# A change to a kernel

A Trainium2 kernel in raw Bass. Each change is traced through the code before it is run; then its result is given, and at the end why.

## The inputs

From the reference program:

~~~python
kernel_name = 'mk_decoder_preln_d1_seqx_r8_90e990'
~~~

The reference program's inputs, by name, type and shape:

~~~text
x: float32 [1, 1024, 128]
ctx_1024: float32 [1, 6404, 128]
L0_attn_down_w: float32 [128, 64]
L0_attn_down_b: float32 [64]
L0_attn_up_w: float32 [64, 128]
L0_attn_up_b: float32 [128]
L0_attn_norm1_w: float32 [64]
L0_attn_norm2_w: float32 [128]
L0_attn_qkv1_w: float32 [32, 96]
L0_attn_qkv1_b: float32 [96]
L0_attn_proj1_w: float32 [32, 32]
L0_attn_proj1_b: float32 [32]
L0_attn_rpb1: float32 [19, 8]
L0_attn_qkv2_w: float32 [32, 96]
L0_attn_qkv2_b: float32 [96]
L0_attn_proj2_w: float32 [32, 32]
L0_attn_proj2_b: float32 [32]
L0_attn_rpb2: float32 [39, 8]
L0_attn_ffn_w1: float32 [128, 256]
L0_attn_ffn_b1: float32 [256]
L0_attn_ffn_w2: float32 [256, 128]
L0_attn_ffn_b2: float32 [128]
L0_xattn_Wq: float32 [128, 128]
L0_ffn_router_w: float32 [128, 8]
L0_ffn_router_b: float32 [8]
L0_ffn_sw1: float32 [128, 256]
L0_ffn_sb1: float32 [256]
L0_ffn_sw2: float32 [256, 128]
L0_ffn_sb2: float32 [128]
L0_ffn_rw1: float32 [8, 128, 256]
L0_ffn_rb1: float32 [8, 256]
L0_ffn_rw2: float32 [8, 256, 128]
L0_ffn_rb2: float32 [8, 128]
~~~

## The kernel

This version passes the check below. Parts that the changes do not touch are left out, as marked.

~~~python
from contextlib import ExitStack
import concourse.bass as bass
from concourse import mybir
F32 = mybir.dt.float32
BF16 = mybir.dt.bfloat16
ALU = mybir.AluOpType
ACT = mybir.ActivationFunctionType
AX = mybir.AxisListType
P = 128
T = 1024
D = 128
NT = T // P
HALVES = 2
TH = NT // HALVES
CH = T // HALVES
DI = 64
C = DI // 2
HD = 4
HID = 256
NC = HID // P
# ... lines 21 to 24 left out
BRANCHES = (dict(w=10, groups=2, windows=(52, 51)), dict(w=20, groups=4, windows=(27, 25)))
# ... lines 26 to 34 left out
V_N2, V_B1, V_UPB, V_PB, V_N1, V_EB1 = 0, 1, 3, 4, 5, 7
NV = V_EB1 + EX * NC
R_DB, R_B2, R_RB = 0, DI, DI + D
NR = R_RB + E
def spread(ap, axis, n):
    ap = ap.unsqueeze(axis)
    shape = list(ap.shape)
    shape[axis] = n
    return ap.broadcast_to(shape)
def decoder_layer(nc, x, x_t, ctx_t, wq, wq_t, down_w, centre, identity, causal, up_w, proj_t, qkv_w,
                  bias10, bias20, fold, ffn_w1, ffn_w2, router_w, tri, cols, rows, moe_w1, moe_w2, moe_b2, out):
    with ExitStack() as stack:
        def sb(name, shape, dt=F32):
            return stack.enter_context(nc.sbuf_tensor(name, shape, dt))
        def sem(name):
            return stack.enter_context(nc.semaphore(name))
        ps = stack.enter_context(nc.psum_tensor("ps", [P, 8, 512], F32))
# ... lines 52 to 54 left out
        wq_sb = sb("wq_sb", [P, D])
# ... lines 56 to 58 left out
        ident = sb("ident", [P, P])
        causal_sb = sb("causal_sb", [P, P])
        up_sb = sb("up_sb", [C, 2, D])
        upb_sb = sb("upb_sb", [DI, D])
        projT_sb = sb("projT_sb", [C, 2, P])
# ... lines 64 to 69 left out
        cols_sb = sb("cols_sb", [P, NV])
# ... lines 71 to 74 left out
        elems = [b["w"] * b["nh"] * b["w"] for b in BRANCHES]
        relb = [[sb(f"relb{b['w']}_{h}", [P, n]) for h in range(2)] for b, n in zip(BRANCHES, elems)]
# ... lines 77 to 80 left out
        pu = [sb(f"pu{b['w']}", [P, 4, D]) for b in BRANCHES]
        out_bias = sb("out_bias", [P, 1])
        st = sb("st", [P, NT, 6])
        mv = sb("mv", [P, NT, 2])
        rstd0 = sb("rstd0", [P, NT])
        xn = sb("xn", [P, NT, D])
        xs = sb("xs", [P, NT, D])
        xi = sb("xi", [P, NT, DI])
        xi2 = sb("xi2", [P, NT, DI])
        ss = sb("ss", [P, NT])
# ... lines 91 to 100 stand in the diff
        xp = [sb(f"xp_{h}", [P, TH, D]) for h in range(2)]
        sq = [sb(f"sq_{h}", [P, TH, D]) for h in range(2)]
# ... lines 103 to 105 left out
        ffn_hid = [sb(f"ffn_hid_{h}", [P, NC, CH]) for h in range(2)]
# ... lines 107 to 113 left out
        kT = sb("kT", [P, T])
        gT = sb("gT", [P, T])
        v_sb = sb("v_sb", [P, NT, D])
        pr = sb("pr", [P, 2, T])
        prT = sb("prT", [P, 2, T])
# ... lines 119 to 125 stand in the diff
        lsum = [sb(f"lsum_{h}", [P, TH]) for h in range(2)]
        gt = [sb(f"gt_{h}", [P, TH, E * E]) for h in range(2)]
        eq = [sb(f"eq_{h}", [P, TH, E * E]) for h in range(2)]
# ... lines 129 to 134 stand in the diff
        ld_vec = sem("ld_vec")
        ld_proj = sem("ld_proj")
        ld_ctx = sem("ld_ctx")
        ld_qkvw = sem("ld_qkvw")
        ld_bias = sem("ld_bias")
# ... lines 140 to 146 left out
        win_clear = sem("win_clear")
        casts = sem("casts")
        relb_ready = sem("relb_ready")
        setup_ps = sem("setup_ps")
        downc_ready = sem("downc_ready")
        pu_ready = sem("pu_ready")
        out_bias_ready = sem("out_bias_ready")
# ... lines 154 to 160 left out
        xn_ready = sem("xn_ready")
        win_ps = [sem("win10_ps"), sem("win20_ps")]
# ... lines 163 to 168 stand in the diff
        ot_ps = [sem("ot10_ps"), sem("ot20_ps")]
        ot_ready = [sem("ot10_ready"), sem("ot20_ready")]
# ... lines 171 to 182 left out
        ffn_h_ready = sem("ffn_h_ready")
# ... lines 184 to 191 left out
        k_ready = sem("k_ready")
        g_ps = sem("g_ps")
        g_ready = sem("g_ready")
        v_ps = sem("v_ps")
        v_ready = sem("v_ready")
# ... lines 197 to 206 left out
        xf_ready = sem("xf_ready")
# ... lines 208 to 216 left out
        acc_start = sem("acc_start")
        moe_h_ps = sem("moe_h_ps")
        moe_h_ready = sem("moe_h_ready")
        moe_ps = sem("moe_ps")
        moe_taken = sem("moe_taken")
# ... lines 222 to 227 stand in the diff
            if t < 4:
                return [("act" if t % 2 else "dve", 0, t + 1)]
            return [("dve", 0, 4), ("act", 4, t + 1)]
        def pT_count(t, engine):
            return sum(e == engine for u in range(t + 1) for e, _, _ in pT_parts(u))
# ... lines 233 to 239 left out
        def _(sp):
            sp.dma_start(xT_sb[:], x_t).then_inc(ld_xT, 16)
            sp.dma_start(rows_sb[:], rows.partition_broadcast(P)).then_inc(ld_vec, 16)
            sp.dma_start(cols_sb[:], cols).then_inc(ld_vec, 16)
            sp.dma_start(ident[:], identity).then_inc(ld_vec, 16)
# ... lines 245 to 247 left out
            sp.dma_start(wq_sb[:], wq).then_inc(ld_ctx, 16)
            sp.dma_start(projT_sb[:], proj_t).then_inc(ld_proj, 16)
            sp.dma_start(up_sb[:], up_w.rearrange("(b c) n -> c b n", b=2)).then_inc(ld_proj, 16)
            sp.dma_start(upb_sb[:], up_w).then_inc(ld_proj, 16)
            sp.dma_start(relb[1][1][:], bias20).then_inc(ld_bias, 16)
            sp.dma_start(relb[0][1][:], bias10).then_inc(ld_bias, 16)
# ... lines 254 to 263 left out
            for h in range(HALVES):
                for t in range(TH):
                    sp.wait_ge(moe_taken, (h * EX + EX - 1) * TH + t + 1)
                    sp.dma_start(out_v[:, h * TH + t, :], acc[:, h * TH + t, :]).then_inc(stored, 16)
            sp.wait_ge(stored, 16 * NT)
        @block.gpsimd
        def _(pool):
            steps = [0]
            def step(ins):
                steps[0] += 1
                ins.then_inc(pool_step, 1)
            def settle():
                pool.wait_ge(pool_step, steps[0])
# ... lines 277 to 290 left out
            for b in (1, 0):
# ... lines 292 to 295 left out
                for g in range(br["groups"]):
                    p = g * br["slots"]
                    v = relb[b][0][p:p + 1, :].rearrange("p (i h j) -> p i h j", i=w, h=br["nh"])
                    pool.tensor_scalar_add(v[:, 0:s, :, s:w], v[:, 0:s, :, s:w], -100.0).then_inc(relb_ready, 1)
                    parts += 1
                    pool.wait_ge(relb_ready, parts)
                    pool.tensor_scalar_add(v[:, s:w, :, 0:s], v[:, s:w, :, 0:s], -100.0).then_inc(relb_ready, 1)
                    parts += 1
                    pool.wait_ge(relb_ready, parts)
# ... lines 305 to 310 left out
            pool.tensor_copy(ident16[:], ident[:]).then_inc(casts, 1)
            pool.tensor_copy(causal16[:], causal_sb[:]).then_inc(casts, 1)
            for h in range(HALVES):
# ... lines 314 to 318 left out
                pool.tensor_tensor(xs[:, hs, :], xs[:, hs, :],
                                   spread(rows_sb[:, R_B2:R_B2 + D], 1, TH), ALU.add).then_inc(xs_ready, 1)
# ... lines 321 to 324 left out
        def window_part(b, h):
            a, z = BRANCHES[b]["first"]
            cut = BRANCHES[b]["windows"][0] * BRANCHES[b]["w"] - a
            src = ps[0:C, 2 + 2 * b:4 + 2 * b, :].rearrange("p a n -> p (a n)")
            if h == 0:
                return winT[b][0:C, a:a + cut], src[:, 0:cut]
            return winT[b][0:C, XCOLS + z + cut:XCOLS + z + T], src[:, cut:T]
        @block.scalar
        def _(act):
            act.dma_start(down_sb[:], down_w).then_inc(ld_down, 16)
            act.dma_start(centre_sb[:], centre).then_inc(ld_down, 16)
            act.dma_start(x_sb[:], x.rearrange("o (t p) d -> (o p) t d", p=P)).then_inc(ld_x, 16)
# ... lines 337 to 345 stand in the diff
            window_cols(1, 1)
            window_cols(0, 0)
            window_cols(0, 1)
            def qkv_copy(b, h):
                br = BRANCHES[b]
                act.wait_ge(qkv_ps[b], h + 1)
                src = ps[:, qkv_bank(b, h), 0:br["w"] * br["cols"]].rearrange("p (i n) -> p i n", i=br["w"])
                act.activation(qkv[b][h][:], src, ACT.Copy).then_inc(qkv_act[b], 1)
            qkv_copy(1, 0)
            qkv_copy(0, 0)
            act.wait_ge(k_ps, 1)
            act.activation(kT[:].rearrange("p (a n) -> p a n", a=2), ps[:, 6:8, :], ACT.Copy).then_inc(k_ready, 1)
            act.wait_ge(setup_ps, 2)
            act.wait_ge(cleared, 2)
            for b in range(2):
                for g in range(4):
                    r = slice(32 * g, 32 * g + 32)
# ... lines 363 to 376 stand in the diff
                act.activation(sc[b][:], sc[b][:], ACT.Exp).then_inc(exp_ready[b], 1)
            def ot_copy(b, h):
                act.wait_ge(ot_ps[b], h + 1)
                if h:
                    act.wait_ge(xc_ps[b], h)
                act.activation(ot[b][:], ps[:, bank(h, 1 - b), 0:ot[b].shape[1]], ACT.Copy).then_inc(ot_ready[b], 1)
            def xc20_copy(h):
# ... lines 384 to 387 left out
                for a in range(2):
                    src = ps[:, bank(h, 2 + a), :].rearrange("p (i c s) -> p i c s", i=2, s=br["slots"])
                    src = src[:, :, 0:br["chunks"], 0:n]
                    dst = xcT[:, at:at + n * br["w"]].rearrange("p (s c i) -> p i c s", c=br["chunks"], i=4)
                    act.activation(dst[:, 2 * a:2 * a + 2], src, ACT.Identity,
                                   bias=out_bias[:, 0:1]).then_inc(xc20_ready, 1)
            def hT_copy(h):
                act.wait_ge(hT_ps, h + 1)
                act.activation(hT[h][:], ps[:, bank(h, 3), :], ACT.Copy,
                               scale=cols_sb[:, V_N2:V_N2 + 1]).then_inc(hT_ready, 1)
            def ffn_gelu(h):
                for c in range(NC):
                    act.wait_ge(ffn_h_ps, h * NC + c + 1)
                    act.activation(ffn_hid[h][:, c, :], ps[:, bank(h, c), :], ACT.Gelu,
                                   bias=cols_sb[:, V_B1 + c:V_B1 + c + 1]).then_inc(ffn_h_ready, 1)
            def xlT_copy(h):
                act.wait_ge(xlT_ps, h + 1)
                act.activation(xlT[h][:], ps[:, bank(h, 3), :], ACT.Copy).then_inc(xlT_ready, 1)
            def softmax(t):
                act.wait_ge(max_ready, t + 1)
                if t >= 2:
                    act.wait_ge(pT_ps, parts_before(t - 1))
                n = P * (t + 1)
                act.activation(pr[:, t % 2, 0:n], score_banks(t)[:, 0:n], ACT.Exp, bias=nmx[:, t:t + 1],
                               accum_out=den[:, t:t + 1]).then_inc(p_ready, 1)
            def pT_copy(t):
                for n, (engine, a, z) in enumerate(pT_parts(t)):
                    if engine == "act":
                        act.wait_ge(pT_ps, parts_before(t) + n + 1)
                        if t >= 2:
                            act.wait_ge(pv_ps, t - 1)
                        act.activation(prT[:, t % 2, a * P:z * P], ps[:, bank(t // TH, 2), 0:(z - a) * P],
                                       ACT.Copy).then_inc(pT_act, 1)
            def xfT_copy(h):
                act.wait_ge(xfT_ps, h + 1)
                act.activation(xfT[h][:], ps[:, bank(h, 2), :], ACT.Copy).then_inc(xfT_ready, 1)
# ... lines 424 to 426 left out
            def wT_copy(h):
                act.wait_ge(wT_ps, h + 1)
                act.activation(wT[h][:], ps[0:EX, bank(h, 2), :], ACT.Copy).then_inc(wT_ready, 1)
            def moe_gelu(h, e):
                k = h * EX + e
                for c in range(NC):
                    act.wait_ge(moe_h_ps, k * NC + c + 1)
                    if k >= 2:
                        act.wait_ge(moe_ps, k - 1)
# ... lines 436 to 452 stand in the diff
            pT_copy(1)
# ... lines 454 to 486 stand in the diff
            for e in range(EX):
                moe_gelu(1, e)
        @block.vector
        def _(dve):
            steps = [0]
            def step(ins):
                steps[0] += 1
                ins.then_inc(dve_step, 1)
            def settle():
                dve.wait_ge(dve_step, steps[0])
            for b in (1, 0):
# ... lines 498 to 501 left out
                dve.memset(winT[b][0:C, XCOLS + z + T:2 * XCOLS], 0.0).then_inc(win_clear, 1)
                dve.memset(winT[b][C:C + 1, :], 1.0).then_inc(win_clear, 1)
# ... lines 504 to 512 left out
            dve.tensor_tensor(xi[:], ps[:, 1, :].rearrange("p (t n) -> p t n", t=NT),
                              spread(rstd0[:], 2, DI), ALU.mult).then_inc(xi_taken, 1)
# ... lines 515 to 518 left out
            settle()
            dve.tensor_reduce(ss[:], xi2[:], AX.X, ALU.add).then_inc(ss_ready, 1)
            dve.wait_ge(stats0, NT)
            for t in range(NT):
                step(dve.tensor_scalar(xn[:, t, :], x_sb[:, t, :], mv[:, t, 0:1], rstd0[:, t:t + 1],
                                       ALU.subtract, ALU.mult))
# ... lines 525 to 531 stand in the diff
            def heads(ap, nh, d):
                return ap.rearrange("p i (h d) -> p i h d", d=HD)[:, :, :, d]
# ... lines 534 to 581 stand in the diff
                    dve.wait_ge(ot_ps[b], h)
# ... lines 583 to 589 stand in the diff
                br = BRANCHES[0]
                dve.wait_ge(xc_ps[0], h + 1)
# ... lines 592 to 594 left out
                for a in range(2):
                    chunks = br["chunks"] - a
                    src = ps[:, bank(h, a), :].rearrange("p (i c s) -> p i c s", i=2, s=br["slots"])
                    dst = xcT[:, at:at + (n + 1) * br["w"]]
                    for i in range(2):
                        j = 2 * a + i
                        d = dst[:, j:j + n * br["w"]].rearrange("p (s k) -> p k s", k=br["w"])[:, 0:4 * chunks - 3:4, :]
                        dve.tensor_tensor(d, src[:, i, 0:chunks, 0:n], d, ALU.add).then_inc(xc_ready, 1)
            def xp_squares(h):
                hs = slice(h * TH, (h + 1) * TH)
                dve.wait_ge(xc_tok_ps, h + 1)
                dve.tensor_tensor(xp[h][:], ps[:, bank(h, 2), :].rearrange("p (t d) -> p t d", t=TH), xn[:, hs, :],
                                  ALU.add).then_inc(xp_ready, 1)
                dve.wait_ge(xp_ready, h + 1)
                step(dve.tensor_tensor(sq[h][:], xp[h][:], xp[h][:], ALU.mult))
                settle()
                dve.tensor_reduce(ss2[h][:], sq[h][:], AX.X, ALU.add).then_inc(ss2_ready, 1)
            def xp_norm(h):
                dve.wait_ge(rstd2_ready, h + 1)
                dve.tensor_tensor(sq[h][:], xp[h][:], spread(rstd2[h][:], 2, D), ALU.mult).then_inc(h_ready, 1)
# ... lines 615 to 620 left out
            def layernorm(src, h, stats, rstd_ready, ready):
                dve.wait_ge(stats, TH * (h + 1))
                dve.wait_ge(rstd_ready, h + 1)
                for t in range(TH):
                    dve.tensor_scalar(xl[h][:, t, :], src[:, t, :], mv2[h][:, t, 0:1], rstd3[h][:, t:t + 1],
                                      ALU.subtract, ALU.mult).then_inc(ready, 1)
            def x1_moments(h):
                dve.wait_ge(ffn_ps, h + 1)
                dve.wait_ge(xs_ready, h + 1)
                dve.tensor_tensor(x1[h][:], ps[:, bank(h, 2), :].rearrange("p (t d) -> p t d", t=TH),
                                  xs[:, h * TH:(h + 1) * TH, :], ALU.add).then_inc(x1_ready, 1)
                dve.wait_ge(x1_ready, h + 1)
                moments(x1[h], h, stats2)
            def x1_norm(h):
                layernorm(x1[h], h, stats2, rstd3_ready, xl_ready)
            def row_max(t):
                dve.wait_ge(s_ps, t + 1)
                dve.tensor_reduce(nmx[:, t:t + 1], score_banks(t)[:, 0:P * (t + 1)], AX.X, ALU.max,
                                  negate=True).then_inc(max_ready, 1)
            def pT_copy(t):
                for n, (engine, a, z) in enumerate(pT_parts(t)):
                    if engine == "dve":
                        dve.wait_ge(pT_ps, parts_before(t) + n + 1)
                        if t >= 2:
                            dve.wait_ge(pv_ps, t - 1)
                        dve.tensor_copy(prT[:, t % 2, a * P:z * P],
                                        ps[:, bank(t // TH, 2), 0:(z - a) * P]).then_inc(pT_dve, 1)
            def x2_tile(t):
                h = t // TH
                dve.wait_ge(p_ready, t + 1)
                step(dve.reciprocal(rden[:, t:t + 1], den[:, t:t + 1]))
                settle()
                dve.wait_ge(pv_ps, t + 1)
                dve.scalar_tensor_tensor(x2[h][:, t % TH, :], ps[:, bank(h, 3), 0:D], rden[:, t:t + 1],
                                         x1[h][:, t % TH, :], ALU.mult, ALU.add).then_inc(x2_ready, 1)
# ... lines 656 to 660 left out
            def router_logits(h):
# ... lines 662 to 667 left out
                dve.tensor_tensor(lg[h][:], lg[h][:], spread(lmx[h][:], 2, E), ALU.subtract).then_inc(lg_ready, 1)
            def router(h):
# ... lines 670 to 681 left out
                settle()
                step(dve.tensor_tensor(gt[h][:], gt[h][:], eq[h][:], ALU.add))
                settle()
                step(dve.tensor_reduce(eq[h][:, :, 0:E], gt[h][:].rearrange("p t (e f) -> p t e f", e=E), AX.X, ALU.add))
                settle()
                dve.scalar_tensor_tensor(wts[h][:, :, 0:E], eq[h][:, :, 0:E], 2.0, lg[h][:], ALU.is_lt, ALU.mult)\
# ... lines 688 to 695 stand in the diff
                    dve.wait_ge(wts_ready, h + 1)
                    dve.wait_ge(acc_start, h + 1)
# ... lines 698 to 700 left out
                for t in range(TH):
                    g = h * TH + t
# ... lines 703 to 771 stand in the diff
            router(1)
            acc_begin(1)
            for e in range(EX):
                moe_add(1, e)
        @block.tensor
        def _(pe):
            def mm(dst, lhs, rhs, start=True, stop=True):
                return pe.matmul(dst, lhs, rhs, start=start, stop=stop)
            pe.wait_ge(ld_down, 32)
            mm(ps[:, 7, 0:DI], centre_sb[:], down_sb[:]).then_inc(setup_ps, 1)
# ... lines 782 to 795 left out
            def qkv_rows(b, h):
                br = BRANCHES[b]
                pe.wait_ge(win_ready[b], h + 1)
# ... lines 799 to 801 left out
                for i in range(br["w"]):
                    for g in range(br["groups"]):
                        last = mm(ps[g * s:(g + 1) * s, qkv_bank(b, h), i * n:(i + 1) * n], cols[:, i, :],
                                  qkvw_sb[:, b, g * n:(g + 1) * n])
                last.then_inc(qkv_ps[b], 1)
            pe.wait_ge(xin_ready, 1)
            pe.wait_ge(ld_vec, 48)
# ... lines 809 to 815 stand in the diff
            pe.wait_ge(ld_proj, 48)
            pe.wait_ge(win_ready[0], 2)
            for b in range(2):
# ... lines 819 to 842 stand in the diff
                    last = mm(ps[:, bank(h, 1 - b), c * s:(c + 1) * s],
                              ox[b][:, 4 * c:4 * c + 4, :].rearrange("p i c -> p (i c)"), fold_ap)
                last.then_inc(ot_ps[b], 1)
            def out_project(b, h):
                br = BRANCHES[b]
                s, n = br["slots"], br["chunks"]
                pe.wait_ge(ot_ready[b], h + 1)
                if b == 1:
# ... lines 851 to 858 stand in the diff
                    last = mm(ps[:, at + i // 2, (i % 2) * 256:(i % 2) * 256 + cols], pu[b][:, i, :], ot[b][:, 0:cols])
                last.then_inc(xc_ps[b], 1)
            def to_tokens(h):
                pe.wait_ge(xc_ready, 4 * (h + 1))
                pe.wait_ge(xc20_ready, 2 * (h + 1))
                for t in range(TH):
                    at = MARGIN + (h * TH + t) * P
                    last = pe.transpose(ps[:, bank(h, 2), t * P:(t + 1) * P], xcT[:, at:at + P], ident[:])
                last.then_inc(xc_tok_ps, 1)
            def h_columns(h):
                pe.wait_ge(h_ready, h + 1)
                for t in range(TH):
                    last = pe.transpose(ps[:, bank(h, 3), t * P:(t + 1) * P], sq[h][:, t, :], ident[:])
                last.then_inc(hT_ps, 1)
            def ffn_hidden(h):
                pe.wait_ge(hT_ready, h + 1)
                for c in range(NC):
                    mm(ps[:, bank(h, c), :], ffn_w1_sb[:, c * P:(c + 1) * P], hT[h][:]).then_inc(ffn_h_ps, 1)
            def ffn_output(h):
                pe.wait_ge(xp_ready, h + 1)
                pe.wait_ge(ffn_h_ready, NC * (h + 1))
                for t in range(TH):
                    for c in range(NC):
                        last = mm(ps[:, bank(h, 2), t * D:(t + 1) * D], ffn_hid[h][:, c, t * P:(t + 1) * P],
                                  ffn_w2_sb[:, c, :], start=(c == 0), stop=(c == NC - 1))
                last.then_inc(ffn_ps, 1)
            def xl_columns(h):
                pe.wait_ge(xl_ready, TH * (h + 1))
                for t in range(TH):
                    last = pe.transpose(ps[:, bank(h, 3), t * P:(t + 1) * P], xl[h][:, t, :], ident[:])
                last.then_inc(xlT_ps, 1)
            def scores(t):
                h = t // TH
                if t % TH == 0:
# ... lines 893 to 899 stand in the diff
                    pe.wait_ge(p_ready, t - back + 1)
                q = xlT[h][:, (t % TH) * P:(t % TH + 1) * P]
                for a in range(t // 4 + 1):
                    n = min(512, P * (t + 1) - a * 512)
                    dst = score_banks(t)[:, a * 512:a * 512 + n]
# ... lines 905 to 915 left out
            def p_columns(t, n):
# ... lines 917 to 921 left out
                for k in range(a, z):
                    last = pe.transpose(ps[:, bank(t // TH, 2), (k - a) * P:(k - a + 1) * P],
                                        pr[:, t % 2, k * P:(k + 1) * P], ident[:])
# ... lines 925 to 932 stand in the diff
                    last = mm(ps[:, bank(t // TH, 3), 0:D], prT[:, t % 2, k * P:(k + 1) * P], v_sb[:, k, :],
                              start=(k == 0), stop=(k == t))
                last.then_inc(pv_ps, 1)
            def xf_columns(h):
                pe.wait_ge(xf_ready, TH * (h + 1))
# ... lines 938 to 957 left out
            def hidden(h, e):
                k = h * EX + e
                if k == 0:
                    pe.wait_ge(ld_moe, 48)
                    pe.wait_ge(p_ready, TH)
                for c in range(NC):
                    if k:
                        pe.wait_ge(moe_h_ready, NC * (k - 1) + c + 1)
                    mm(ps[:, c, :], moe_w1_sb[:, e, c * P:(c + 1) * P], xfT[h][:]).then_inc(moe_h_ps, 1)
            def output(h, e):
                k = h * EX + e
                pe.wait_ge(moe_h_ready, NC * (k + 1))
                if k == 0:
                    pe.wait_ge(wT_ready, 1)
                elif k == 1:
                    pe.wait_ge(acc_start, 1)
                else:
                    pe.wait_ge(moe_taken, TH * (k - 1))
                for t in range(TH):
                    for c in range(NC):
# ... lines 978 to 1045 stand in the diff
            weight_rows(1)
            expert_bias(1)
            for e in range(EX):
                if e + 1 < EX:
                    hidden(1, e + 1)
# ... lines 1051 to 1112 left out
~~~

## The check

Each version is built for the chip and then run in the instruction-level simulator with its race detector on. The run must end, and the outputs must be finite and agree with the reference within bounds. A version can fail by a data race, a semaphore race, a deadlock, NaN or inf, wrong values, a read of memory that it has not written, or a refusal by the build. The simulator fills memory that was never written with NaN and refuses most reads of bytes that still belong to an earlier tile.

## Change 1, to the kernel above

~~~diff
--- before.py
+++ after.py
@@ -91,10 +91,11 @@
         rstd1 = sb("rstd1", [P, NT])
         winT = [sb(f"winT{b['w']}", [C + 1, HALVES * XCOLS]) for b in BRANCHES]
         qkv = [[sb(f"qkv{b['w']}_{h}", [P, b["w"], b["cols"]]) for h in range(2)] for b in BRANCHES]
-        prod = sb("prod", [P, HD, elems[1]])
+        prod = [sb(f"prod{b['w']}", [P, HD, n]) for b, n in zip(BRANCHES, elems)]
+        half_ident = sb("half_ident", [P, P])
         sc = [sb(f"sc{b['w']}", [P, n]) for b, n in zip(BRANCHES, elems)]
         stat = [sb(f"stat{b['w']}", [P, 3, b["w"] * b["nh"]]) for b in BRANCHES]
-        ou = [sb(f"ou{b['w']}", [P, HD, b["w"] * b["nh"]]) for b in BRANCHES]
+        ou = sb("ou", [P, HD, BRANCHES[0]["w"] * BRANCHES[0]["nh"]])
         ox = [sb(f"ox{b['w']}", [P, 4 * b["chunks"], C]) for b in BRANCHES]
         ot = [sb(f"ot{b['w']}", [P, b["chunks"] * b["slots"]]) for b in BRANCHES]
         xcT = sb("xcT", [P, 1100])
@@ -119,7 +120,6 @@
         nmx = sb("nmx", [P, NT])
         den = sb("den", [P, NT])
         rden = sb("rden", [P, NT])
-        x2 = [sb(f"x2_{h}", [P, TH, D]) for h in range(2)]
         xfT = [sb(f"xfT_{h}", [P, CH]) for h in range(2)]
         lg = [sb(f"lg_{h}", [P, TH, E]) for h in range(2)]
         lmx = [sb(f"lmx_{h}", [P, TH]) for h in range(2)]
@@ -129,6 +129,7 @@
         wts = [sb(f"wts_{h}", [P, TH, EX]) for h in range(2)]
         wT = [sb(f"wT_{h}", [EX, CH]) for h in range(2)]
         acc = sb("acc", [P, NT, D])
+        x2 = [acc[:, h * TH:(h + 1) * TH, :] for h in range(2)]
         ld_down = sem("ld_down")
         ld_xT = sem("ld_xT")
         ld_x = sem("ld_x")
@@ -163,6 +164,11 @@
         win_ready = [sem("win10_ready"), sem("win20_ready")]
         qkv_ps = [sem("qkv10_ps"), sem("qkv20_ps")]
         qkv_act = [sem("qkv10_act"), sem("qkv20_act")]
+        half_ready = sem("half_ready")
+        qk_ready = [sem("qk10_ready"), sem("qk20_ready")]
+        qk_ps = [sem("qk10_ps"), sem("qk20_ps")]
+        wv_ready = [sem("wv10_ready"), sem("wv20_ready")]
+        wv_ps = [sem("wv10_ps"), sem("wv20_ps")]
         sc_ready = [sem("sc10_ready"), sem("sc20_ready")]
         exp_ready = [sem("exp10_ready"), sem("exp20_ready")]
         ox_ready = [sem("ox10_ready"), sem("ox20_ready")]
@@ -222,6 +228,18 @@
         block = stack.enter_context(nc.Block())
         def qkv_bank(b, h):
             return 4 * h + 1 - b
+        def window_sum(b, h):
+            if b == 0:
+                return ps[:, 4 * h + 1:4 * h + 2, 0:400]
+            return ps[:, 4 * h:4 * h + 4:3, 0:400]
+        def window_out(b, h):
+            return ps[:, 4 * h + 1 - b, 0:HD * BRANCHES[b]["w"] * BRANCHES[b]["nh"]]
+        def qk_parts(h):
+            return 2 if h == 0 else HD
+        def values_on_pe(b, h):
+            return b == 1 or h == 1
+        def wv_before(b, h):
+            return sum(values_on_pe(b, u) for u in range(h + 1))
         def bank(h, n):
             return 4 * h + n
         def pT_parts(t):
@@ -337,9 +355,10 @@
             act.wait_ge(setup_ps, 1)
             act.activation(downc[:], ps[:, 7, 0:DI], ACT.Copy).then_inc(downc_ready, 1)
             act.wait_ge(ld_vec, 48)
+            act.activation(half_ident[:], ident[:], ACT.Copy, scale=0.5).then_inc(half_ready, 1)
             def window_cols(b, h):
                 act.wait_ge(win_ps[b], 1)
-                act.wait_ge(win_clear, 5)
+                act.wait_ge(win_clear, 4)
                 dst, src = window_part(b, h)
                 act.activation(dst, src, ACT.Copy, scale=cols_sb[0:C, V_N1 + b:V_N1 + b + 1]).then_inc(win_ready[b], 1)
             act.wait_ge(win_ready[1], 1)
@@ -363,14 +382,13 @@
                     act.activation(pu[b][r, g, :], ps[r, 2, 128 * b:128 + 128 * b], ACT.Copy).then_inc(pu_ready, 1)
             act.activation(out_bias[:], ps[:, 2, 256:257], ACT.Identity,
                            bias=cols_sb[:, V_UPB:V_UPB + 1]).then_inc(out_bias_ready, 1)
-            qkv_copy(1, 1)
-            qkv_copy(0, 1)
-            act.wait_ge(g_ps, 1)
-            act.activation(gT[:].rearrange("p (a n) -> p a n", a=2), ps[:, 6:8, :], ACT.Copy,
-                           scale=float(D) ** -0.5).then_inc(g_ready, 1)
+            def g_copy():
+                act.wait_ge(g_ps, 1)
+                act.activation(gT[:].rearrange("p (a n) -> p a n", a=2), ps[:, 0:2, :], ACT.Copy,
+                               scale=float(D) ** -0.5).then_inc(g_ready, 1)
             def v_copy():
                 act.wait_ge(v_ps, 1)
-                act.activation(v_sb[:].rearrange("p (a t) d -> p a (t d)", a=2), ps[:, 6:8, :],
+                act.activation(v_sb[:].rearrange("p (a t) d -> p a (t d)", a=2), ps[:, 0:2, :],
                                ACT.Copy).then_inc(v_ready, 1)
             def window_exp(b, h):
                 act.wait_ge(sc_ready[b], h + 1)
@@ -436,17 +454,21 @@
                     i = V_EB1 + e * NC + c
                     act.activation(hid[:, k % 2, c, :], ps[:, c, :], ACT.Gelu,
                                    bias=cols_sb[:, i:i + 1]).then_inc(moe_h_ready, 1)
+            qkv_copy(0, 1)
             window_exp(1, 0)
-            v_copy()
             window_exp(0, 0)
+            qkv_copy(1, 1)
             ot_copy(1, 0)
             xc20_copy(0)
             ot_copy(0, 0)
+            window_exp(0, 1)
             hT_copy(0)
             ffn_gelu(0)
+            g_copy()
+            v_copy()
             xlT_copy(0)
+            window_exp(1, 1)
             softmax(0)
-            window_exp(1, 1)
             softmax(1)
             pT_copy(0)
             softmax(2)
@@ -454,33 +476,32 @@
             softmax(3)
             pT_copy(2)
             pT_copy(3)
-            window_exp(0, 1)
+            ot_copy(1, 1)
+            xc20_copy(1)
+            ot_copy(0, 1)
             xfT_copy(0)
             router_exp(0)
             wT_copy(0)
             moe_gelu(0, 0)
-            ot_copy(1, 1)
             moe_gelu(0, 1)
-            xc20_copy(1)
-            ot_copy(0, 1)
+            hT_copy(1)
             moe_gelu(0, 2)
+            ffn_gelu(1)
             moe_gelu(0, 3)
-            hT_copy(1)
             moe_gelu(0, 4)
-            ffn_gelu(1)
+            xlT_copy(1)
             moe_gelu(0, 5)
+            softmax(4)
+            softmax(5)
+            pT_copy(4)
             moe_gelu(0, 6)
-            xlT_copy(1)
-            softmax(4)
-            moe_gelu(0, 7)
-            pT_copy(4)
-            softmax(5)
-            moe_gelu(0, 8)
             pT_copy(5)
             softmax(6)
             pT_copy(6)
+            moe_gelu(0, 7)
             softmax(7)
             pT_copy(7)
+            moe_gelu(0, 8)
             xfT_copy(1)
             router_exp(1)
             wT_copy(1)
@@ -525,7 +546,6 @@
             dve.wait_ge(rstd1_ready, 1)
             dve.tensor_tensor(xi2[:], xi[:], spread(rstd1[:], 2, DI), ALU.mult).then_inc(xin_ready, 1)
             dve.wait_ge(win_clear, 4)
-            dve.memset(winT[0][0:C, 0:1], 0.0).then_inc(win_clear, 1)
             dve.wait_ge(win_ps[1], 1)
             dst, src = window_part(1, 0)
             dve.tensor_scalar(dst, src, cols_sb[0:C, V_N1 + 1:V_N1 + 2], None, ALU.mult).then_inc(win_ready[1], 1)
@@ -534,48 +554,57 @@
             SHAPE = "p (i h j) -> p i h j"
             def window_products(b, h):
                 br = BRANCHES[b]
-                w, nh, n = br["w"], br["nh"], elems[b]
+                w, nh = br["w"], br["nh"]
                 dve.wait_ge(qkv_act[b], h + 1)
+                if h and values_on_pe(b, h - 1):
+                    dve.wait_ge(wv_ps[b], wv_before(b, h - 1))
                 t = qkv[b][h]
                 for d in range(HD):
                     q = heads(t[:, :, 0:HD * nh], nh, d)
                     k = heads(t[:, :, HD * nh:2 * HD * nh], nh, d).rearrange("p j h -> p h j")
-                    step(dve.tensor_tensor(prod[:, d, 0:n].rearrange(SHAPE, i=w, h=nh),
-                                           spread(q, 3, w), spread(k, 1, w), ALU.mult))
+                    product = dve.tensor_tensor(prod[b][:, d, :].rearrange(SHAPE, i=w, h=nh),
+                                                spread(q, 3, w), spread(k, 1, w), ALU.mult)
+                    if qk_parts(h) == HD:
+                        product.then_inc(qk_ready[b], 1)
+                        continue
+                    step(product)
+                    if d % 2:
+                        settle()
+                        dve.tensor_tensor(prod[b][:, d - 1, :], prod[b][:, d - 1, :], prod[b][:, d, :],
+                                          ALU.add).then_inc(qk_ready[b], 1)
             def window_scores(b, h):
-                w, n = BRANCHES[b]["w"], elems[b]
-                settle()
-                step(dve.tensor_tensor(prod[:, 0:2, 0:n], prod[:, 0:2, 0:n], prod[:, 2:4, 0:n], ALU.add))
-                settle()
-                step(dve.tensor_tensor(prod[:, 0, 0:n], prod[:, 0, 0:n], prod[:, 1, 0:n], ALU.add))
-                settle()
-                if h == 0:
-                    dve.wait_ge(relb_ready, 8 if b else 12)
-                step(dve.scalar_tensor_tensor(sc[b][:], prod[:, 0, 0:n], float(HD) ** -0.5, relb[b][h][:],
-                                              ALU.mult, ALU.add))
-                settle()
-                rows3 = sc[b][:].rearrange("p (r j) -> p r j", j=w)
-                step(dve.tensor_reduce(stat[b][:, 0, :], rows3, AX.X, ALU.max))
-                settle()
-                dve.tensor_tensor(rows3, rows3, spread(stat[b][:, 0, :], 2, w), ALU.subtract).then_inc(sc_ready[b], 1)
+                w = BRANCHES[b]["w"]
+                dve.wait_ge(qk_ps[b], h + 1)
+                scores = window_sum(b, h).rearrange("p a (r j) -> p a r j", j=w)
+                rows4 = sc[b][:].rearrange("p (a r j) -> p a r j", a=b + 1, j=w)
+                top = stat[b][:, 0, :].rearrange("p (a r) -> p a r", a=b + 1)
+                step(dve.tensor_reduce(top, scores, AX.X, ALU.max))
+                settle()
+                dve.tensor_tensor(rows4, scores, spread(top, 3, w), ALU.subtract).then_inc(sc_ready[b], 1)
             def window_weighted(b, h):
                 br = BRANCHES[b]
-                w, nh, n = br["w"], br["nh"], elems[b]
+                w, nh = br["w"], br["nh"]
                 dve.wait_ge(exp_ready[b], h + 1)
                 rows3 = sc[b][:].rearrange("p (r j) -> p r j", j=w)
-                step(dve.tensor_reduce(stat[b][:, 1, :], rows3, AX.X, ALU.add))
-                settle()
-                step(dve.reciprocal(stat[b][:, 2, :], stat[b][:, 1, :]))
                 t = qkv[b][h]
                 for d in range(HD):
                     v = heads(t[:, :, 2 * HD * nh:3 * HD * nh], nh, d).rearrange("p j h -> p h j")
-                    step(dve.tensor_tensor(prod[:, d, 0:n].rearrange(SHAPE, i=w, h=nh),
-                                           sc[b][:].rearrange(SHAPE, i=w, h=nh), spread(v, 1, w), ALU.mult))
+                    dve.tensor_tensor(prod[b][:, d, :].rearrange(SHAPE, i=w, h=nh),
+                                      sc[b][:].rearrange(SHAPE, i=w, h=nh), spread(v, 1, w),
+                                      ALU.mult).then_inc(wv_ready[b], 1)
+                step(dve.tensor_reduce(stat[b][:, 1, :], rows3, AX.X, ALU.add))
+                settle()
+                step(dve.reciprocal(stat[b][:, 2, :], stat[b][:, 1, :]))
             def window_values(b, h):
                 br = BRANCHES[b]
-                w, nh, n = br["w"], br["nh"], elems[b]
-                settle()
-                step(dve.tensor_reduce(ou[b][:], prod[:, :, 0:n].rearrange("p d (r j) -> p d r j", j=w), AX.X, ALU.add))
+                w, nh = br["w"], br["nh"]
+                if values_on_pe(b, h):
+                    dve.wait_ge(wv_ps[b], wv_before(b, h))
+                    values = window_out(b, h).rearrange("p (d r) -> p d r", d=HD)
+                else:
+                    dve.wait_ge(wv_ready[b], HD * (h + 1))
+                    step(dve.tensor_reduce(ou[:], prod[b][:].rearrange("p d (r j) -> p d r j", j=w), AX.X, ALU.add))
+                    values = ou[:]
                 settle()
                 dve.wait_ge(cleared, 4)
                 if h:
@@ -583,7 +612,7 @@
                 for g in range(br["groups"]):
                     r = slice(g * br["slots"], (g + 1) * br["slots"])
                     dst = ox[b][r, 0:w, g * HD * nh:(g + 1) * HD * nh].rearrange("p i (h d) -> p d i h", d=HD)
-                    src = ou[b][r, :, :].rearrange("p d (i h) -> p d i h", h=nh)
+                    src = values[r].rearrange("p d (i h) -> p d i h", h=nh)
                     rec = spread(stat[b][r, 2, :].rearrange("p (i h) -> p i h", h=nh), 1, HD)
                     dve.tensor_tensor(dst, src, rec, ALU.mult).then_inc(ox_ready[b], 1)
             def xc_add(h):
@@ -688,8 +717,8 @@
                    .then_inc(wts_ready, 1)
             def acc_begin(h):
                 dve.wait_ge(b2_ps, h + 1)
-                dve.tensor_tensor(acc[:, h * TH:(h + 1) * TH, :], ps[:, bank(h, 3), :].rearrange("p (t d) -> p t d", t=TH),
-                                  x2[h][:], ALU.add).then_inc(acc_start, 1)
+                dve.wait_ge(xf_ready, TH * (h + 1))
+                dve.tensor_tensor(x2[h], ps[:, bank(h, 3), :].rearrange("p (t d) -> p t d", t=TH), x2[h], ALU.add).then_inc(acc_start, 1)
             def moe_add(h, e):
                 k = h * EX + e
                 if e == 0:
@@ -703,69 +732,69 @@
                     dve.scalar_tensor_tensor(acc[:, g, :], ps[:, 2 + k % 2, t * D:(t + 1) * D], wts[h][:, t, e:e + 1],
                                              acc[:, g, :], ALU.mult, ALU.add).then_inc(moe_taken, 1)
             window_products(1, 0)
+            window_products(0, 0)
             window_scores(1, 0)
-            window_products(0, 0)
+            window_weighted(1, 0)
             window_scores(0, 0)
-            window_weighted(1, 0)
-            window_values(1, 0)
             window_weighted(0, 0)
             window_values(0, 0)
+            window_values(1, 0)
+            window_products(0, 1)
             window_products(1, 1)
             xc_add(0)
             xp_squares(0)
+            window_scores(0, 1)
             xp_norm(0)
+            window_weighted(0, 1)
+            x1_moments(0)
             window_scores(1, 1)
-            x1_moments(0)
             x1_norm(0)
-            window_products(0, 1)
+            window_weighted(1, 1)
             row_max(0)
             row_max(1)
             pT_copy(0)
             x2_tile(0)
             row_max(2)
-            window_scores(0, 1)
+            window_values(0, 1)
             pT_copy(1)
             x2_tile(1)
             row_max(3)
             pT_copy(2)
             x2_tile(2)
+            window_values(1, 1)
             pT_copy(3)
             x2_tile(3)
             x2_moments(0)
             x2_norm(0)
-            window_weighted(1, 1)
+            xc_add(1)
             router_logits(0)
             router(0)
-            window_values(1, 1)
-            window_weighted(0, 1)
+            xp_squares(1)
             acc_begin(0)
-            window_values(0, 1)
             moe_add(0, 0)
+            xp_norm(1)
             moe_add(0, 1)
-            xc_add(1)
-            xp_squares(1)
-            xp_norm(1)
+            x1_moments(1)
             moe_add(0, 2)
+            x1_norm(1)
             moe_add(0, 3)
+            row_max(4)
             moe_add(0, 4)
-            x1_moments(1)
-            x1_norm(1)
-            moe_add(0, 5)
-            row_max(4)
-            moe_add(0, 6)
             pT_copy(4)
             x2_tile(4)
             row_max(5)
-            moe_add(0, 7)
+            moe_add(0, 5)
             pT_copy(5)
             x2_tile(5)
             row_max(6)
-            moe_add(0, 8)
             pT_copy(6)
+            moe_add(0, 6)
             x2_tile(6)
             row_max(7)
             pT_copy(7)
+            moe_add(0, 7)
             x2_tile(7)
+            moe_add(0, 8)
             x2_moments(1)
             x2_norm(1)
             router_logits(1)
@@ -809,7 +838,7 @@
             channels(1)
             channels(0)
             pe.wait_ge(ld_qkvw, 16)
-            pe.wait_ge(win_clear, 5)
+            pe.wait_ge(win_clear, 4)
             qkv_rows(1, 0)
             pe.wait_ge(xi_taken, 1)
             qkv_rows(0, 0)
@@ -819,24 +848,54 @@
                 mm(ps[:, 2, 128 * b:128 + 128 * b], projT_sb[:, b, :], up_sb[:, b, :])
             mm(ps[:, 2, 256:257], upb_sb[:], cols_sb[0:DI, V_PB:V_PB + 1]).then_inc(setup_ps, 1)
             pe.wait_ge(win_ready[1], 2)
-            qkv_rows(1, 1)
-            qkv_rows(0, 1)
-            pe.wait_ge(k_ready, 1)
-            for a in range(2):
-                last = mm(ps[:, 6 + a, :], wq_sb[:], kT[:, a * 512:(a + 1) * 512])
-            last.then_inc(g_ps, 1)
-            pe.wait_ge(g_ready, 1)
-            for t in range(NT):
-                last = pe.transpose(ps[:, 6 + t // 4, (t % 4) * P:(t % 4 + 1) * P], kT[:, t * P:(t + 1) * P], ident[:])
-            last.then_inc(v_ps, 1)
+            def qk_sum(b, h, n):
+                banks = window_sum(b, h)
+                if n == 0:
+                    pe.wait_ge(qkv_act[b], h + 1)
+                    if b == 1 and h == 0:
+                        pe.wait_ge(win_ready[0], 2)
+                        pe.wait_ge(half_ready, 1)
+                    if b == 1 and h == 1:
+                        pe.wait_ge(k_ready, 1)
+                pe.wait_ge(qk_ready[b], sum(qk_parts(u) for u in range(h)) + n + 1)
+                src = prod[b][:, n * HD // qk_parts(h), :]
+                for a in range(b + 1):
+                    last = mm(banks[:, a, :], half_ident[:], src[:, 400 * a:400 * a + 400],
+                              start=(n == 0), stop=(n == qk_parts(h) - 1))
+                if n == qk_parts(h) - 1:
+                    last.then_inc(qk_ps[b], 1)
+                if n == 0:
+                    if h == 0:
+                        pe.wait_ge(relb_ready, 8 if b else 12)
+                    else:
+                        pe.wait_ge(ld_bias, 32)
+                    for a in range(b + 1):
+                        mm(banks[:, a, :], ident[:], relb[b][h][:, 400 * a:400 * a + 400], start=False, stop=False)
+            def value_sum(b, h, d):
+                w = BRANCHES[b]["w"]
+                n = w * BRANCHES[b]["nh"]
+                pe.wait_ge(wv_ready[b], HD * h + d + 2)
+                src = prod[b][:, d:d + 2, :].rearrange("p d (r j) -> p d r j", j=w)
+                dst = window_out(b, h)[:, d * n:(d + 2) * n].rearrange("p (d r) -> p d r", d=2)
+                for j in range(w):
+                    last = mm(dst, ident[:], src[:, :, :, j], start=(j == 0), stop=(j == w - 1))
+                if d + 2 == HD:
+                    last.then_inc(wv_ps[b], 1)
+            def scores_side():
+                pe.wait_ge(ffn_h_ready, NC)
+                for a in range(2):
+                    last = mm(ps[:, a, :], wq_sb[:], kT[:, a * 512:(a + 1) * 512])
+                last.then_inc(g_ps, 1)
+            def v_rows():
+                pe.wait_ge(g_ready, 1)
+                for t in range(NT):
+                    last = pe.transpose(ps[:, t // 4, (t % 4) * P:(t % 4 + 1) * P], kT[:, t * P:(t + 1) * P], ident[:])
+                last.then_inc(v_ps, 1)
             def out_columns(b, h):
                 br = BRANCHES[b]
                 pe.wait_ge(ox_ready[b], br["groups"] * (h + 1))
                 if h == 0:
                     pe.wait_ge(ld_ffn, 48)
-                    pe.wait_ge(qkv_act[b], 1)
-                else:
-                    pe.wait_ge(qkv_act[b], 2)
                 s = br["slots"]
                 fold_ap = fold_sb[:, 0:64] if b == 0 else fold_sb[:, 64:96]
                 for c in range(br["chunks"]):
@@ -851,8 +910,6 @@
                     if h == 0:
                         pe.wait_ge(pu_ready, 8)
                         pe.wait_ge(out_bias_ready, 1)
-                    else:
-                        pe.wait_ge(v_ready, 1)
                 at = bank(h, 2 * b)
                 for i in range(4):
                     cols = (n if i < 2 or br["w"] % 4 == 0 else n - 1) * s
@@ -893,7 +950,7 @@
                     pe.wait_ge(xlT_ready, h + 1)
                     pe.wait_ge(ffn_h_ready, NC * (h + 1))
                 if t == 0:
-                    pe.wait_ge(g_ready, 1)
+                    pe.wait_ge(v_ready, 1)
                     pe.wait_ge(casts, 2)
                 back = 2 if h == 0 else 1
                 if t % TH >= back:
@@ -925,8 +982,6 @@
                 last.then_inc(pT_ps, 1)
             def values(t):
                 columns_copied(t, len(pT_parts(t)))
-                if t == 0:
-                    pe.wait_ge(v_ready, 1)
                 if t % TH:
                     pe.wait_ge(x2_ready, t)
                 for k in range(t + 1):
@@ -978,68 +1033,94 @@
                         last = mm(ps[:, 2 + k % 2, t * D:(t + 1) * D], hid[:, k % 2, c, t * P:(t + 1) * P],
                                   moe_w2_sb[:, e, c, :], start=(c == 0), stop=(c == NC - 1))
                 last.then_inc(moe_ps, 1)
+            qk_sum(1, 0, 0)
+            qk_sum(1, 0, 1)
+            qkv_rows(0, 1)
+            qk_sum(0, 0, 0)
+            qk_sum(0, 0, 1)
+            value_sum(1, 0, 0)
+            value_sum(1, 0, 2)
+            qkv_rows(1, 1)
             out_columns(1, 0)
             out_project(1, 0)
             out_columns(0, 0)
             out_project(0, 0)
+            for n in range(HD):
+                qk_sum(0, 1, n)
             to_tokens(0)
+            qk_sum(1, 1, 0)
+            qk_sum(1, 1, 1)
             h_columns(0)
             ffn_hidden(0)
+            qk_sum(1, 1, 2)
             ffn_output(0)
+            qk_sum(1, 1, 3)
+            scores_side()
+            v_rows()
             xl_columns(0)
             scores(0)
-            for t in range(TH):
-                if t + 1 < TH:
-                    scores(t + 1)
-                p_columns(t, 0)
-                values(t)
+            scores(1)
+            value_sum(0, 1, 0)
+            p_columns(0, 0)
+            values(0)
+            scores(2)
+            value_sum(0, 1, 2)
+            p_columns(1, 0)
+            values(1)
+            scores(3)
+            value_sum(1, 1, 0)
+            p_columns(2, 0)
+            values(2)
+            value_sum(1, 1, 2)
+            p_columns(3, 0)
+            values(3)
+            out_columns(1, 1)
+            out_project(1, 1)
+            out_columns(0, 1)
+            out_project(0, 1)
             xf_columns(0)
             router_logits(0)
             hidden(0, 0)
+            to_tokens(1)
             weight_rows(0)
             expert_bias(0)
             hidden(0, 1)
             output(0, 0)
-            out_columns(1, 1)
+            h_columns(1)
             hidden(0, 2)
-            out_project(1, 1)
             output(0, 1)
-            out_columns(0, 1)
+            ffn_hidden(1)
             hidden(0, 3)
-            out_project(0, 1)
+            ffn_output(1)
             output(0, 2)
-            to_tokens(1)
             hidden(0, 4)
             output(0, 3)
-            h_columns(1)
+            xl_columns(1)
             hidden(0, 5)
-            ffn_hidden(1)
+            scores(4)
             output(0, 4)
-            ffn_output(1)
-            hidden(0, 6)
-            output(0, 5)
-            xl_columns(1)
-            hidden(0, 7)
-            scores(4)
-            output(0, 6)
             p_columns(4, 0)
             scores(5)
             p_columns(4, 1)
-            hidden(0, 8)
+            hidden(0, 6)
             values(4)
             p_columns(5, 0)
-            output(0, 7)
+            output(0, 5)
             p_columns(5, 1)
             scores(6)
             values(5)
-            output(0, 8)
+            hidden(0, 7)
             p_columns(6, 0)
+            output(0, 6)
             p_columns(6, 1)
             scores(7)
             values(6)
+            hidden(0, 8)
             p_columns(7, 0)
+            output(0, 7)
             p_columns(7, 1)
             values(7)
+            output(0, 8)
             xf_columns(1)
             router_logits(1)
             hidden(1, 0)
~~~

### Trace

1. Hunks in order.
 - `prod` becomes one buffer per branch. `half_ident` is new, `ou` is single, and `x2` becomes a view of `acc`.
 - New semaphores: `half_ready`, `qk_ready`, `qk_ps`, `wv_ready`, `wv_ps`.
 - New helpers: `window_sum` (bank 4h+1 for b=0; 4h and 4h+3 for b=1), `window_out` (bank 4h+1-b), `qk_parts`, `values_on_pe`, `wv_before`.
 - ScalarE: builds `half_ident`; `win_clear` 5 becomes 4; g and v move from banks 6:8 to 0:2; its call list is reordered.
 - VectorE: the `winT[0][0:C, 0:1]` memset goes; window functions are rewritten for sums on TensorE; `acc_begin` works in place; the call list is reordered.
 - TensorE: `qk_sum`, `value_sum`, `scores_side` and `v_rows` are new; some waits go; the call list is reordered.

2. `win_clear`. The printed memsets give two increments per branch, 4 in all, and the removed memset made 5. Both waits drop to 4, so the count agrees. Whether column 0 of `winT[0]` is cleared elsewhere depends on `first` and on lines 498-501, which are left out. No verdict rests on it.

3. Score arithmetic. 800 elements at w=20 give nh=2, and 400 at w=10 give nh=4. Each `qk_sum` matmul covers 400 fp32 columns, inside one 512-column bank. For h=0, VectorE adds pairs into `prod[b][:, 0]` and `prod[b][:, 2]`, and `n * HD // qk_parts(h)` gives 0 and 2. For h=1 it gives 0..3. The `qk_ready` targets are 1, 2 and then 3..6, against 2+4 increments. The 0.5 in `half_ident` equals `HD ** -0.5`. The chain closes in value.

4. Accumulation flags. In `qk_sum(1, 1, *)` the group in banks 4 and 7 stays open across `h_columns(0)` (bank 3), `ffn_hidden(0)` (0, 1) and `ffn_output(0)` (2). The Trainium skill's PSUM page says that a first matmul clears written bits only in its own bank; no other start lands in 4 or 7, so the partial sum survives. In `value_sum` the d=2 group clears bits beside the finished d=0 columns, but the data stay, and nothing accumulates there afterwards.

5. Bank reuse. Bank 0 for `qk_sum(1, 0, 0)` follows `pe.wait_ge(qkv_act[b], h + 1)`. Bank 3 follows `pe.wait_ge(win_ready[0], 2)`. Bank 7 for h=1 follows `pe.wait_ge(k_ready, 1)`. `value_sum(1, 0, 0)` rewrites bank 0 after `wv_ready[1] >= 2`, which lies behind the exp and hence behind the subtract that read bank 0. g into 0:2 waits for `ffn_h_ready >= 2`, v for `g_ready`, `scores(0)` for `v_ready`. These are ordered.

6. Operands. `window_scores` takes one PSUM and one SBUF input, as does the PSUM path of `window_values`. The `ou` path has two SBUF inputs starting at the same partition. All are legal.

7. `x2` on `acc`. `acc_begin` reads and writes the same elements after `xf_ready >= TH * (h + 1)`. The stores wait on `moe_taken` of the last expert. No early store follows from the printed lines.

8. First-half order. ScalarE runs `softmax(0)`, `softmax(1)`, `pT_copy(0)`. VectorE runs `row_max(0)`, `row_max(1)` before its `pT_copy(0)` and `x2_tile(0)`, so `max_ready` reaches 2 without `values(0)`. `window_values(0, 1)` needs `value_sum(0, 1, 2)`, which follows `scores(2)` on TensorE; that needs only `p_ready >= 1`. `window_values(1, 1)` needs `value_sum(1, 1, 2)`, after `values(2)`, whose copies come earlier on both engines. This half advances.

9. Middle of the expert loop. `hT_copy(1)` needs `xp_norm(1)`, which follows `moe_add(0, 0)`; that needs `output(0, 0)`, ahead of `h_columns(1)`. `ffn_output(1)` follows `hidden(0, 3)`, which needs `moe_gelu(0, 2)`. `xlT_copy(1)` needs `x1_norm(1)` after `moe_add(0, 2)`, and `output(0, 2)` precedes `xl_columns(1)`. `softmax(4)` needs `row_max(4)` after `moe_add(0, 3)`; `output(0, 3)` precedes `scores(4)`. All reachable.

10. Tiles 4 and 5. ScalarE's new list is `moe_gelu(0, 5)`, `softmax(4)`, `softmax(5)`, `pT_copy(4)`. The old list put `pT_copy(4)` before `softmax(5)`. VectorE's list is `row_max(4)`, `moe_add(0, 4)`, `pT_copy(4)`, `x2_tile(4)`, `row_max(5)`. Can ScalarE pass `softmax(5)` before its share of `pT_copy(4)`?
 - `softmax(5)` waits `act.wait_ge(max_ready, t + 1)`, that is 6. Only `row_max` increments it, once per call, and the sixth is `row_max(5)`.
 - `row_max(5)` stands behind `x2_tile(4)`, which has `dve.wait_ge(pv_ps, t + 1)`, that is 5.
 - The fifth `pv_ps` increment is the last matmul of `values(4)`. It begins with `columns_copied(t, len(pT_parts(t)))`.
 - `pT_parts(4)` returns `[("dve", 0, 4), ("act", 4, 5)]`. The second part, `prT[:, 0, 512:640]`, is copied by ScalarE in `pT_copy(4)`, with `pT_act` incremented.
 - That `pT_copy(4)` stands behind `softmax(5)` on the same engine.

11. Does `columns_copied` really require the ScalarE part? Its body is left out, but it is called with both parts, and `values(4)` reads k=4 from `prT`, the very columns that ScalarE copies. `pT_count` counts copies per engine. A wait for all parts is what the call names.

12. Could another route raise `max_ready` or `pv_ps`? `pv_ps` is incremented only in `values`, in order 0..7; `max_ready` only in `row_max`. VectorE waits in its queue at `x2_tile(4)`, ScalarE at `softmax(5)`, and TensorE at `values(4)`, after `scores(5)`, `p_columns(4, 1)` and `hidden(0, 6)`. The ring has no exit, and it is met on every schedule.

13. Weighing. The score arithmetic, bank reuse and flags close on printed lines; the cleared column stays open on unseen lines. The circular wait among `softmax(5)`, `x2_tile(4)` and `values(4)` rests on instruction order and is certain, since nothing else raises those counts. The run is expected to stop there before any later tile is stored.

Verdict before the run: it deadlocks (chance of passing: 4 in 100).

### Result

The version deadlocked.

~~~text
DeadlockException: Deadlock detected!
simulate(): machine quiescent with 9 timeline(s) still parked — deadlock:
  Core 0: DVE waits for PE, PE waits for ACT, ACT waits for DVE.
  Core 0: DVE is stuck at I-748 (TensorScalarPtr, kernel.py:683): pv_ps (Sem190) is 4 and must be >= 5. PE I-1597 (Matmult, kernel.py:808) would add 1, but comes 5 instructions after I-1592, where PE is stuck; 3 more instructions would add to it.
  Core 0: PE is stuck at I-1592 (EventSemaphore, just before kernel.py:808): pT_act (Sem188) is 2 and must be >= 3. ACT I-317 (Activation, kernel.py:437) would add 1, but comes 3 instructions after I-313, where ACT is stuck; 3 more instructions would add to it.
  Core 0: ACT is stuck at I-313 (EventSemaphore, just before kernel.py:429): max_ready (Sem185) is 5 and must be >= 6. DVE I-750 (TensorReduce, kernel.py:667) would add 1, but comes 1 instruction after I-748, where DVE is stuck; 2 more instructions would add to it.
  Core 0: SP is stuck at I-75 (DMACopy, kernel.py:285): moe_taken (Sem208) is 20 and must be >= 33. DVE I-753 (TensorScalarPtr, kernel.py:732) would add 1, but comes 3 instructions after I-748, where DVE is stuck; 51 more instructions would add to it.
  Core 0: PL is stuck at I-169 (TensorScalarPtr, kernel.py:300): stats3 (Sem192) is 4 and must be >= 8. DVE I-809 (BNStatsAggregate, kernel.py:649) would add 1, but comes 43 in
~~~

## Trying a fix

Step 10 found this ring. DVE I-748 needs `pv_ps` 5 and has 4; PE I-1592 needs `pT_act` 3 and has 2; ACT I-313 needs `max_ready` 6 and has 5. ScalarE must run `pT_copy(4)` before `softmax(5)`. The cut PL line is a follower.

~~~diff
--- before.py
+++ after.py
@@ -493,6 +493,6 @@
             moe_gelu(0, 5)
             softmax(4)
+            pT_copy(4)
             softmax(5)
-            pT_copy(4)
             moe_gelu(0, 6)
             pT_copy(5)
~~~

ScalarE's copy needs only `p_columns(4, 1)`, which follows `softmax(4)` and VectorE's copy, so `values(4)`, `x2_tile(4)`, `row_max(5)` and `softmax(5)` follow in turn. The swap changes no count and no space. Tiles 5 to 7 keep each copy ahead of the next maximum, and their interleaved experts find their outputs issued earlier. The remaining risk is a race or wrong value in the second half, which the deadlock hid; that seems small. Chance of passing: 89 in 100.

The patched version passed the check.

The pass confirms that the swap breaks the ring and that no race or wrong value was hidden behind it; the patched version was not run on a chip. It cures the fault and gives up only `softmax(5)` ahead of `pT_copy(4)`. By the code, `row_max(5)` before `x2_tile(4)` would also do, untested, so "must run" in the text of the try is too strong. "needs only" is false: `act.wait_ge(pv_ps, t - 1)` also asks for 3, already met. That `p_columns(4, 1)` follows VectorE's copy rests on left-out lines.

## Why change 1 failed

The deciding rule is in the code and message: an engine parked on a wait cannot reach a later increment in its own stream. Before change 1, `x2_tile(4)` already stood before `row_max(5)`; ScalarE's order, `pT_copy(4)` then `softmax(5)`, protected it. A chip would hang too, since the Trainium skill's overview gives each engine its own instruction stream and its page on debugging hangs names unsatisfiable semaphore waits as a cause.

The trace in hindsight. The forecast was right. Step 10 decided it and step 12 closed the ring. Step 12's claim that only `row_max` raises `max_ready` holds over the printed lines. Step 11 rested on the left-out body of `columns_copied`; the message settles it by showing TensorE waiting for ScalarE's copy. Steps 8 and 9 are borne out by how far the counts came, `moe_taken` standing at five experts of four tiles. Step 2 left the cleared column of `winT[0]` open on unseen lines. The patched version leaves the memset out and passes with finite, agreeing outputs, so under this check the removed memset was not needed; the printed lines still do not show why.

To carry over. When a change reorders the call lists of several engines, follow each wait to the increment that meets it, and check that no chain of such waits leads back to an increment placed later on the engine that is waiting, above all where one tile's copy is split between two engines.
